# A change to a kernel

A Trainium2 kernel in Tile. Each change is traced through the code before it is run; then its result is given, and at the end why.

## The inputs

The reference program's inputs, by name, type and shape:

~~~text
x: float32 [128, 128, 256]
adj: int32 [128, 128, 128]
L0_gnn_weight: float32 [3, 256, 256]
L0_gnn_w_ih: float32 [768, 256]
L0_gnn_w_hh: float32 [768, 256]
L0_gnn_b_ih: float32 [768]
L0_gnn_b_hh: float32 [768]
L1_gnn_W: float32 [256, 256]
L1_gnn_a: float32 [1, 512]
~~~

## The kernel

This version passes the check below.

~~~python
from contextlib import ExitStack
import concourse.bass as bass
import concourse.tile as tile
from concourse import mybir
from concourse.masks import make_identity
from concourse._compat import with_exitstack
F32 = mybir.dt.float32
I32 = mybir.dt.int32
AF = mybir.ActivationFunctionType
ALU = mybir.AluOpType
AX = mybir.AxisListType
P = 128
D = 256
C = D // P
G = 4
T = G * P
H = T // 2
NL = 3
EPS = 1e-5
ALPHA = 0.2
BIG = 1e30
@with_exitstack
def preln_gnn_kernel(
    ctx: ExitStack,
    tc: tile.TileContext,
    x: bass.AP,
    adj: bass.AP,
    weight_t: bass.AP,
    w_ih_t: bass.AP,
    w_hh_t: bass.AP,
    b_ih: bass.AP,
    b_hh: bass.AP,
    gat_w: bass.AP,
    gat_w_t: bass.AP,
    gat_a: bass.AP,
    out: bass.AP,
):
    nc = tc.nc
    B = x.shape[0]
    NG = B // G
    const = ctx.enter_context(tc.tile_pool(name="const", bufs=1))
    io = ctx.enter_context(tc.tile_pool(name="io", bufs=6))
    ps_sum = ctx.enter_context(tc.tile_pool(name="ps_sum", bufs=1, space=bass.MemoryType.PSUM))
    ps_misc = ctx.enter_context(tc.tile_pool(name="ps_misc", bufs=3, space=bass.MemoryType.PSUM))
    def on_pe(instruction):
        tc.keep_in_program_order(instruction)
    put = on_pe
    def misc_bank(name):
        return ps_misc.tile([P, T], F32, tag="misc", name=name)
    gate_bank = misc_bank
    def load(g):
        xt = io.tile([P, G, D], F32, tag="xt", name=f"xt_{g}")
        nc.sync.dma_start(xt, x[g * G : (g + 1) * G].rearrange("b t d -> t b d"))
        at = io.tile([P, G, P], I32, tag="at", name=f"at_{g}", bufs=2)
        nc.sync.dma_start(at, adj[g * G : (g + 1) * G].rearrange("b s t -> s b t"))
        return xt, at
    loaded = {0: load(0)}
    setup = ExitStack()
    once = setup.enter_context(tc.tile_pool(name="once", bufs=1))
    ident = const.tile([P, P], F32, name="ident")
    make_identity(nc, ident)
    mhalf = const.tile([P, G], F32, name="mhalf")
    nc.gpsimd.memset(mhalf, -0.5)
    wih = once.tile([P, C, 3 * D], F32, name="wih")
    nc.sync.dma_start(wih, w_ih_t.rearrange("(c p) o -> p c o", p=P))
    wt = once.tile([P, NL, C, D], F32, name="wt")
    nc.sync.dma_start(
        wt.rearrange("p l c d -> p (l c) d"),
        weight_t.rearrange("l (c p) d -> p (l c) d", p=P),
    )
    whh = once.tile([P, C, 3 * D], F32, name="whh")
    nc.sync.dma_start(whh, w_hh_t.rearrange("(c p) o -> p c o", p=P))
    bih = const.tile([P, 3 * C], F32, name="bih")
    nc.sync.dma_start(bih, b_ih)
    bhh = const.tile([P, 3 * C], F32, name="bhh")
    nc.sync.dma_start(bhh, b_hh)
    gw = once.tile([P, C, D], F32, name="gw")
    nc.sync.dma_start(gw, gat_w.rearrange("(c p) f -> p c f", p=P))
    gwt = const.tile([P, C, D], F32, name="gwt")
    nc.sync.dma_start(gwt, gat_w_t.rearrange("(c p) o -> p c o", p=P))
    ga = const.tile([P, 2 * C], F32, name="ga")
    nc.sync.dma_start(ga, gat_a)
    brz = const.tile([P, 2 * C], F32, name="brz")
    nc.vector.tensor_add(brz, bih[:, 0 : 2 * C], bhh[:, 0 : 2 * C])
    nc.vector.tensor_scalar_mul(brz, brz, 0.5)
    bhn = const.tile([P, C], F32, name="bhn")
    nc.vector.tensor_scalar_mul(bhn, bhh[:, 2 * C : 3 * C], 0.5)
    wf = once.tile([P, NL, C, 3 * D], F32, name="wf")
    for l in range(NL):
        for c in range(C):
            for n in range(2):
                cols = slice(n * 3 * P, (n + 1) * 3 * P)
                pw = gate_bank(f"pw_{l}_{c}_{n}")
                for k in range(C):
                    on_pe(
                        nc.tensor.matmul(
                            pw[:, 0 : 3 * P],
                            wt[:, l, k, c * P : (c + 1) * P],
                            wih[:, k, cols],
                            start=(k == 0),
                            stop=(k == C - 1),
                        )
                    )
                nc.vector.tensor_copy(wf[:, l, c, cols], pw[:, 0 : 3 * P])
    S1, S2, S3, S4, N22, W11, W12 = range(7)
    def stationary_sums(w, name):
        s = const.tile([P, 3, 7, P], F32, name=f"s_{name}")
        v = w.rearrange("p k (g o m) -> p k g o m", g=3, o=2)
        eng = nc.gpsimd
        w11, w21 = v[:, 0, :, 0, :], v[:, 0, :, 1, :]
        w12, w22 = v[:, 1, :, 0, :], v[:, 1, :, 1, :]
        eng.tensor_tensor(s[:, :, S1, :], w21, w22, ALU.add)
        eng.tensor_tensor(s[:, :, S2, :], s[:, :, S1, :], w11, ALU.subtract)
        eng.tensor_tensor(s[:, :, S3, :], w11, w21, ALU.subtract)
        eng.tensor_tensor(s[:, :, S4, :], w12, s[:, :, S2, :], ALU.subtract)
        eng.tensor_scalar(s[:, :, N22, :], w22, -1.0, None, ALU.mult)
        nc.scalar.copy(s[:, :, W11, :], w11)
        nc.scalar.copy(s[:, :, W12, :], w12)
        return s
    s_hh = stationary_sums(whh, "hh")
    s_f = [stationary_sums(wf[:, l], f"f{l}") for l in range(NL)]
    zero = once.tile([P, T], F32, name="zero")
    nc.vector.memset(zero, 0.0)
    c1 = ps_sum.tile([P, 2, T], F32, name="c1")
    c2 = ps_sum.tile([P, 2, H], F32, name="c2")
    u = ps_sum.tile([P, 2, H], F32, name="u")
    m7 = ps_sum.tile([P, 2, H], F32, name="m7")
    for bank in (c1[:, 0, :], c1[:, 1, :], c2.rearrange("p g t -> p (g t)")):
        on_pe(nc.tensor.matmul(bank, ident, zero, start=True, stop=True))
    ab = once.tile([P, 2, C, P], F32, name="ab")
    nc.gpsimd.memset(ab, 1.0)
    wa = const.tile([P, 2, D], F32, name="wa")
    for i in range(2):
        pa = gate_bank(f"pa_{i}")
        for k in range(C):
            col = i * C + k
            nc.vector.tensor_scalar_mul(ab[:, i, k, :], ab[:, i, k, :], ga[:, col : col + 1])
            on_pe(
                nc.tensor.matmul(
                    pa[:, 0:D], ab[:, i, k, :], gw[:, k, :], start=(k == 0), stop=(k == C - 1)
                )
            )
        nc.vector.tensor_copy(wa[:, i, :], pa[:, 0:D])
    setup.close()
    work = ctx.enter_context(tc.tile_pool(name="work", bufs=2))
    gate = ctx.enter_context(tc.tile_pool(name="gate", bufs=2))
    small = ctx.enter_context(tc.tile_pool(name="small", bufs=4))
    PE, ACT, DVE, DVE2, POOL = "PE", "ACT", "DVE", "DVE2", "POOL"
    HOP = 0.15
    class Order:
        def __init__(self):
            self.free = dict.fromkeys((PE, ACT, DVE, POOL, "port"), 0.0)
            self.tasks = []
        def begin(self, engine, ready):
            start = max(self.free[DVE if engine == DVE2 else engine], ready + HOP)
            if engine in (DVE2, POOL):
                start = max(start, self.free["port"])
            return start
        def take(self, engine, length, ready):
            done = self.begin(engine, ready) + length
            self.free[DVE if engine == DVE2 else engine] = done
            if engine in (DVE2, POOL):
                self.free["port"] = done
            return done
        def add(self, rank, generator):
            task = [rank, generator, next(generator, None)]
            if task[2] is not None:
                self.tasks.append(task)
                self.tasks.sort(key=lambda t: t[0])
            return task
        def issue(self, task):
            done = self.take(*task[2])
            try:
                task[2] = task[1].send(done)
            except StopIteration:
                task[2] = None
                self.tasks.remove(task)
            return done
        def fill(self, until, close=()):
            while True:
                best = None
                for task in self.tasks:
                    engine, length, ready = task[2]
                    if engine == PE:
                        continue
                    start = self.begin(engine, ready)
                    late = start + length > until + 0.1 if engine[:3] in close else start >= until
                    if not late and (best is None or start < best[0] - 0.05):
                        best = start, task
                if best is None:
                    return
                self.issue(best[1])
        def matmuls(self, most):
            end = self.free[PE] + most
            while True:
                for task in self.tasks:
                    engine, length, ready = task[2]
                    if engine == PE and ready + HOP <= self.free[PE] + 0.05 and self.free[PE] < end:
                        self.issue(task)
                        break
                else:
                    return
        def finish(self, tasks):
            tasks = [t for t in tasks if t[2] is not None]
            while tasks:
                best = None
                for task in self.tasks:
                    engine, _, ready = task[2]
                    start = self.begin(engine, ready)
                    if engine == PE and start > self.free[PE] + 0.1 and task not in tasks:
                        continue
                    if best is None or start < best[0] - 0.05:
                        best = start, task
                self.issue(best[1])
                tasks = [t for t in tasks if t[2] is not None]
    order = Order()
    def norm_scales(src, ready, name):
        st = small.tile([P, G, 6], F32, tag="st", name=f"st_{name}")
        mv = small.tile([P, G, 2], F32, tag="mv", name=f"mv_{name}")
        for k in range(G):
            t = yield DVE, 0.31, ready
            put(nc.vector.bn_stats(st[:, k, :], src[:, k, :]))
            t = yield DVE, 0.1, t - HOP
            put(nc.vector.bn_aggr(mv[:, k, :], st[:, k, :]))
        t = yield DVE, 0.08, t - HOP
        ve = small.tile([P, G], F32, tag="ve", name=f"ve_{name}")
        put(nc.vector.tensor_scalar_add(ve, mv[:, :, 1], EPS))
        t = yield POOL, 1.05, t
        rstd = small.tile([P, G], F32, tag="rstd", name=f"rstd_{name}")
        put(nc.gpsimd.tensor_tensor(rstd, ve, mhalf, ALU.pow))
        t = yield POOL, 0.2, t - HOP
        nm = small.tile([P, G], F32, tag="nmean", name=f"nmean_{name}")
        put(nc.gpsimd.tensor_scalar(nm, mv[:, :, 0], -1.0, None, ALU.mult))
        t = yield POOL, 0.2, t - HOP
        nb = small.tile([P, G], F32, tag="nb", name=f"nb_{name}")
        put(nc.gpsimd.tensor_tensor(nb, nm, rstd, ALU.mult))
        return rstd, nb, t
    def norm_apply(src, rstd, nb, ready, name):
        h = None
        for k in range(G):
            t = yield ACT, 0.5, ready
            if h is None:
                h = work.tile([P, G, D], F32, tag="h", name=f"h_{name}", bufs=5)
            put(nc.scalar.activation(
                h[:, k, :], src[:, k, :], AF.Relu, bias=nb[:, k : k + 1], scale=rstd[:, k : k + 1]
            ))
        return h, t
    def columns_tile(tag, name):
        return work.tile(
            [P, C, T], F32, tag=tag, name=f"{tag}_{name}", bufs=6 if tag == "hT" else 2
        )
    T1, D1, T2, T4, T3 = range(5)
    def moving_sums(X, ready, name):
        yield DVE2, 0.36, ready
        t = work.tile([P, 5, H], F32, tag=f"t{name[0]}", name=f"t_{name}")
        put(nc.vector.tensor_tensor(t[:, T3, :], X[:, 1, H:T], X[:, 0, H:T], ALU.subtract))
        yield DVE2, 0.62, ready
        put(nc.vector.tensor_tensor(t[:, T1 : D1 + 1, :], X[:, :, H:T], X[:, :, 0:H], ALU.subtract))
        yield DVE2, 0.36, ready
        put(nc.vector.tensor_tensor(t[:, T2, :], X[:, 1, H:T], t[:, T1, :], ALU.subtract))
        done = yield DVE2, 0.36, ready
        put(nc.vector.tensor_tensor(t[:, T4, :], t[:, D1, :], t[:, T1, :], ALU.subtract))
        return t, done
    def to_columns(h, ready, name):
        banks = []
        for c in range(C):
            t = yield PE, 0.44, ready
            pt = misc_bank(f"pt_{name}_{c}")
            for k in range(G):
                put(nc.tensor.transpose(
                    pt[:, k * P : (k + 1) * P], h[:, k, c * P : (c + 1) * P], ident
                ))
            banks.append((pt, t))
        hT = None
        for c, (pt, t) in enumerate(banks):
            t = yield ACT, 0.57, t
            if hT is None:
                hT = columns_tile("hT", name)
            put(nc.scalar.copy(hT[:, c, :], pt))
        return hT, t
    def to_rows(hT, ready, name):
        banks = []
        for half in range(G // 2):
            t = yield PE, 0.44, ready
            pt = misc_bank(f"pr_{name}_{half}").rearrange("p (k d) -> p k d", d=D)
            for k in range(2):
                for c in range(C):
                    n = half * 2 + k
                    put(nc.tensor.transpose(
                        pt[:, k, c * P : (c + 1) * P], hT[:, c, n * P : (n + 1) * P], ident
                    ))
            banks.append((pt, t))
        return banks
    def rows(s, ready, name):
        banks = yield from to_rows(s.hT, ready, name)
        h = None
        for half, (pt, t) in enumerate(banks):
            t = yield ACT, 0.57, t
            if h is None:
                h = work.tile([P, G, D], F32, tag="h", name=f"h_{name}", bufs=5)
            put(nc.scalar.copy(h[:, half * 2 : half * 2 + 2, :], pt))
        return h, t
    def hidden_sums(s, ready, name):
        s.tH, s.tH_ready = yield from moving_sums(s.hT, ready, f"h_{name}")
    def gathered(h, A, ready, name):
        banks = []
        for c in range(C):
            t = yield PE, 0.9, ready
            pa = misc_bank(f"{name}_{c}")
            for k in range(G):
                put(nc.tensor.matmul(
                    pa[:, k * P : (k + 1) * P],
                    h[:, k, c * P : (c + 1) * P],
                    A[:, k, :],
                    start=True,
                    stop=True,
                ))
            banks.append((pa, t))
        return banks
    def inputs(s, ready):
        name = f"{s.g}_{s.l}"
        s.hidden = order.add(1, hidden_sums(s, ready, name))
        if s.l:
            s.h, ready = yield from rows(s, ready, name)
        banks = yield from gathered(s.h, s.A, ready, f"pa_{name}")
        aT = None
        for c, (pa, t) in enumerate(banks):
            t = yield ACT, 0.57, t
            if aT is None:
                aT = columns_tile("aT", name)
            put(nc.scalar.copy(aT[:, c, :], pa))
        s.aT = aT
        s.tA, s.operands_ready = yield from moving_sums(aT, t, f"a_{name}")
    def candidate(s, r, hn, v, ready):
        for o in (1, 0):
            s.v_ready[o] = yield DVE2, 0.62, ready[o]
            put(nc.vector.scalar_tensor_tensor(
                v[:, o, :], r[:, o, :], 1.0, hn[:, o, :], ALU.add, ALU.mult
            ))
    def state(s, o, old, new, v, z, d, ready):
        n = v[:, o, :]
        t = yield ACT, 0.66, ready
        put(nc.scalar.activation(n, n, AF.Tanh, bias=bih[:, 2 * C + o : 2 * C + o + 1], scale=1.0))
        t = yield DVE2, 0.62, t
        put(nc.vector.tensor_tensor(d[:, o, :], old[:, o, :], n, ALU.subtract))
        t = yield DVE2, 0.62, t - HOP
        put(nc.vector.scalar_tensor_tensor(
            d[:, o, :], z[:, o, :], 1.0, d[:, o, :], ALU.add, ALU.mult
        ))
        t = yield DVE2, 0.62, t - HOP
        put(nc.vector.scalar_tensor_tensor(new[:, o, :], d[:, o, :], 0.5, n, ALU.mult, ALU.add))
        s.halves.append(t)
        if len(s.halves) == C:
            s.hT = new
            s.l += 1
            if s.l < NL:
                s.task = order.add(1, inputs(s, max(s.halves)))
            else:
                order.add(2, epilogue(s, max(s.halves)))
    def gru_step(s, last):
        name = f"{s.g}_{s.l}"
        l, hT, aT, tH, tA = s.l, s.hT, s.aT, s.tH, s.tA
        def half(X, c, n):
            return X[:, c, n * H : (n + 1) * H]
        hid, given = (s_hh, hT, tH), (s_f[l], aT, tA)
        def product(gates, to, weight, raw, sums, ready=0.0, first=False, close=()):
            for q, (gate_no, ends) in enumerate(gates):
                for i, (S, X, t) in enumerate(ends):
                    put(nc.tensor.matmul(
                        to(q), S[:, gate_no, weight, :], half(X, *raw) if raw else t[:, sums, :],
                        start=first and q == 0 and i == 0, stop=(i == len(ends) - 1),
                        skip_group_check=True,
                    ))
            admit()
            done = order.take(PE, 1.3, ready)
            order.fill(done, close)
            order.matmuls(1.0)
            return done
        def blocks(no, gates):
            m = gate.tile([P, 2, H], F32, tag="m", name=f"m_{name}_{no}")
            c22 = gate.tile([P, 2, H], F32, tag="c22", name=f"c22_{name}_{no}")
            done = product(gates, lambda q: u[:, q, :], W11, (0, 0), None, banks["u"], True, (ACT,))
            t = order.take(ACT, 0.57, max(done, banks["c1"]))
            put(nc.scalar.copy(c1[:, :, 0:H], u))
            done = product(gates, lambda q: m7[:, q, :], S3, None, T3, 0.0, True, (ACT,))
            tm = order.take(ACT, 0.57, done)
            put(nc.scalar.copy(m, m7))
            done = product(gates, lambda q: u[:, q, :], S2, None, T2, t, False, (DVE,))
            t = order.take(DVE, 0.62, max(done, tm, banks["c2"]))
            put(nc.vector.tensor_tensor(c2, u, m, ALU.add))
            product(gates, lambda q: c1[:, q, 0:H], W12, (1, 0), None)
            done = product(gates, lambda q: u[:, q, :], S1, None, T1, t, False, (ACT,))
            t = order.take(ACT, 0.57, done)
            put(nc.scalar.copy(c1[:, :, H:T], u))
            order.fill(t, (DVE,))
            tc22 = banks["u"] = order.take(DVE, 0.62, t)
            put(nc.vector.tensor_tensor(c22, u, m, ALU.add))
            done = product(gates, lambda q: c2[:, q, :], N22, None, T4, 0.0, False, (ACT, DVE))
            yield c22, tc22, done
            done = product(
                gates, lambda q: c1[:, q, H:T], S4, (1, 1), None, t, False, (ACT, DVE)
            )
            yield c22, tc22, done
        phase = blocks(0, [(0, (hid, given)), (2, (hid,))])
        c22, t22, done = next(phase)
        r = gate.tile([P, C, T], F32, tag="r", name=f"r_{name}", bufs=1)
        hn = gate.tile([P, C, T], F32, tag="hn", name=f"hn_{name}", bufs=1)
        v = gate.tile([P, C, T], F32, tag="v", name=f"v_{name}")
        def reset(o, cols, src, length, ready):
            t = order.take(ACT, length, ready)
            put(nc.scalar.activation(
                r[:, o, cols], src, AF.Tanh, bias=brz[:, o : o + 1], scale=0.5
            ))
            return t
        def state_half(o, cols, src, length, ready):
            t = order.take(ACT, length, ready)
            put(nc.scalar.activation(
                hn[:, o, cols], src, AF.Identity, bias=bhn[:, o : o + 1], scale=0.5
            ))
            return t
        low, high, full = slice(0, H), slice(H, T), slice(0, T)
        reset(1, high, c22[:, 0, :], 0.38, t22)
        reset(1, low, c2[:, 0, :], 0.38, done)
        banks["c2"] = state_half(1, low, c2[:, 1, :], 0.38, done)
        _, _, done = next(phase)
        reset(0, full, c1[:, 0, :], 0.6, done)
        banks["c1"] = state_half(0, full, c1[:, 1, :], 0.6, done)
        t1 = state_half(1, high, c22[:, 1, :], 0.38, t22)
        s.v_ready = [0.0, 0.0]
        half_task = order.add(0, candidate(s, r, hn, v, (banks["c1"], t1)))
        phase = blocks(1, [(1, (hid, given)), (2, (given,))])
        c22, t22, done = next(phase)
        order.finish([half_task])
        order.finish(last)
        z = gate.tile([P, C, T], F32, tag="z", name=f"z_{name}", bufs=1)
        d = gate.tile([P, C, T], F32, tag="d", name=f"d_{name}", bufs=1)
        def update(o, cols, src, length, ready):
            t = order.take(ACT, length, ready)
            put(nc.scalar.activation(
                z[:, o, cols], src, AF.Tanh, bias=brz[:, C + o : C + o + 1], scale=0.5
            ))
            return t
        def add_half(o, cols, src, length, ready):
            t = order.take(DVE, length, max(ready, s.v_ready[o]))
            put(nc.vector.tensor_tensor(v[:, o, cols], v[:, o, cols], src, ALU.add))
            return t
        add_half(1, high, c22[:, 1, :], 0.38, t22)
        update(1, high, c22[:, 0, :], 0.38, t22)
        tv = add_half(1, low, c2[:, 1, :], 0.38, done)
        banks["c2"] = update(1, low, c2[:, 0, :], 0.38, tv)
        s.halves = []
        new = columns_tile("hT", name)
        first = order.add(0, state(s, 1, hT, new, v, z, d, tv))
        _, _, done = next(phase)
        t = update(0, full, c1[:, 0, :], 0.6, done)
        t = banks["c1"] = add_half(0, full, c1[:, 1, :], 0.62, t)
        return [first, order.add(0, state(s, 0, hT, new, v, z, d, t))]
    banks = dict.fromkeys(("u", "c1", "c2"), 0.0)
    class Group:
        def __init__(self, g):
            self.g, self.l = g, 0
            self.xt, self.at = loaded.pop(g) if g in loaded else load(g)
    def prologue(s, ready):
        g = s.g
        t = yield DVE, 0.36, ready
        s.A = work.tile([P, G, P], F32, tag="A", name=f"A_{g}", bufs=4)
        put(nc.vector.tensor_scalar(s.A, s.at, 0.0, None, ALU.not_equal))
        rstd, nb, t = yield from norm_scales(s.xt, ready, f"a{g}")
        s.h, t = yield from norm_apply(s.xt, rstd, nb, t, f"a{g}")
        s.hT, s.hT_ready = yield from to_columns(s.h, t, f"a{g}")
    def epilogue(s, ready):
        g = s.g
        x1 = s.xt
        banks = yield from to_rows(s.hT, ready, f"{g}_o")
        for half, (pt, t) in enumerate(banks):
            t = yield DVE, 0.62, t
            n = slice(half * 2, half * 2 + 2)
            put(nc.vector.tensor_add(x1[:, n, :], x1[:, n, :], pt))
        rstd, nb, t = yield from norm_scales(x1, t - HOP, f"b{g}")
        h, t = yield from norm_apply(x1, rstd, nb, t, f"b{g}")
        v = small.tile([P, 2, G], F32, tag="s", name=f"s_{g}")
        for i in (1, 0):
            for k in range(G):
                t = yield DVE2, 0.47, t
                junk = work.tile([P, D], F32, tag="junk", name=f"junk_{g}_{k}_{i}", bufs=1)
                put(nc.vector.scalar_tensor_tensor(
                    junk, h[:, k, :], 1.0, wa[:, i, :], ALU.mult, ALU.mult,
                    accum_out=v[:, i, k : k + 1],
                ))
        t = yield PE, 0.44, t
        p2 = misc_bank(f"ps2_{g}")
        for k in range(G):
            put(nc.tensor.transpose(
                p2[:, k * P : (k + 1) * P], v[:, 1, k : k + 1].to_broadcast([P, P]), ident
            ))
        ready = t
        e = None
        for k in range(G):
            t = yield ACT, 0.3, ready
            if e is None:
                e = work.tile([P, G, P], F32, tag="e", name=f"e_{g}")
            put(nc.scalar.activation(
                e[:, k, :], p2[:, k * P : (k + 1) * P], AF.Identity,
                bias=v[:, 0, k : k + 1], scale=1.0,
            ))
        le = e
        t = yield DVE2, 0.62, t
        put(nc.vector.scalar_tensor_tensor(le, e, ALPHA, e, ALU.mult, ALU.max))
        off_ready = yield DVE, 0.36, ready
        off = work.tile([P, G, P], F32, tag="off", name=f"off_{g}", bufs=1)
        put(nc.vector.tensor_scalar(off, s.A, -1.0, BIG, ALU.add, ALU.mult))
        live.remove(s)
        t = yield DVE2, 0.62, max(t, off_ready) - HOP
        put(nc.vector.tensor_tensor(le, le, off, ALU.add))
        t = yield DVE, 0.62, t - HOP
        nm = small.tile([P, G], F32, tag="nm", name=f"nm_{g}")
        put(nc.vector.tensor_reduce(nm, le, AX.X, ALU.max, negate=True))
        pr = le
        ready = t
        total = small.tile([P, G], F32, tag="total", name=f"total_{g}")
        for k in range(G):
            t = yield ACT, 0.5, ready
            put(nc.scalar.activation(
                pr[:, k, :], le[:, k, :], AF.Exp, bias=nm[:, k : k + 1], scale=1.0,
                accum_out=total[:, k : k + 1],
            ))
        ready = t
        t = yield PE, 0.44, ready
        pp = misc_bank(f"pp_{g}")
        for k in range(G):
            put(nc.tensor.transpose(pp[:, k * P : (k + 1) * P], pr[:, k, :], ident))
        t = yield ACT, 0.57, t
        prT = work.tile([P, G, P], F32, tag="prT", name=f"prT_{g}")
        put(nc.scalar.copy(prT.rearrange("p k s -> p (k s)"), pp))
        yield DVE, 0.1, ready
        inv = small.tile([P, G], F32, tag="inv", name=f"inv_{g}")
        put(nc.vector.reciprocal(inv, total))
        yield DVE, 0.1, ready
        rs = small.tile([P, G], F32, tag="rs", name=f"rs_{g}")
        put(nc.vector.scalar_tensor_tensor(rs, nm, BIG / 10, inv, ALU.is_lt, ALU.mult))
        banks = yield from gathered(h, prT, t, f"pq_{g}")
        hs = None
        for c, (pq, t) in enumerate(banks):
            t = yield ACT, 0.57, t
            if hs is None:
                hs = work.tile([P, C, T], F32, tag="hs", name=f"hs_{g}")
            put(nc.scalar.copy(hs[:, c, :], pq))
        ready = t
        for half in range(G // 2):
            t = yield PE, 1.73, ready
            po = misc_bank(f"po_{g}_{half}").rearrange("p (k d) -> p k d", d=D)
            for j in range(2):
                k = half * 2 + j
                for c in range(C):
                    put(nc.tensor.matmul(
                        po[:, j, :], hs[:, c, k * P : (k + 1) * P], gwt[:, c, :],
                        start=(c == 0), stop=(c == C - 1),
                    ))
            for j in range(2):
                k = half * 2 + j
                t2 = yield DVE, 0.4, t
                put(nc.vector.scalar_tensor_tensor(
                    x1[:, k, :], po[:, j, :], rs[:, k : k + 1], x1[:, k, :], ALU.mult, ALU.add
                ))
        nc.sync.dma_start(out[g * G : (g + 1) * G].rearrange("b t d -> t b d"), x1)
    pending = list(range(NG))
    waiting, live = [], []
    LIVE = 4
    def admit():
        if pending and not waiting and len(live) < LIVE:
            s = Group(pending.pop(0))
            live.append(s)
            s.prologue = order.add(3, prologue(s, order.free[PE] + 8.0 if s.g > 1 else 0.0))
            waiting.append(s)
    def enter():
        while pending and not waiting:
            order.finish([t for t in order.tasks if t[0] == 2][:1])
            admit()
        if not waiting:
            return None
        s = waiting.pop(0)
        order.finish([s.prologue])
        s.task = order.add(1, inputs(s, s.hT_ready))
        s.state = [s.task]
        admit()
        return s
    admit()
    lanes = [enter(), None]
    last = lanes[0].state
    turn = 0
    while lanes[0] or lanes[1]:
        me, other = turn % 2, (turn + 1) % 2
        turn += 1
        if lanes[other] is None:
            lanes[other] = enter()
        s = lanes[me]
        if s is None:
            continue
        order.finish(s.state)
        order.finish([s.task, s.hidden])
        at = max(s.operands_ready, s.tH_ready) - 1.3
        order.free[PE] = max(order.free[PE], at)
        final = s.l == NL - 1
        last = s.state = gru_step(s, last)
        if final:
            lanes[me] = None
    while order.tasks:
        order.finish(list(order.tasks))
_OUT = (128, 128, 256)
def kernel(x, adj, L0_gnn_weight, L0_gnn_w_ih, L0_gnn_w_hh, L0_gnn_b_ih, L0_gnn_b_hh, L1_gnn_W, L1_gnn_a):
    import numpy as np
    import concourse.bacc as bacc
    from concourse.bass_utils import run_bass_kernel_spmd
    def laid(a):
        return np.ascontiguousarray(a)
    arrays = {
        "in_x": laid(x),
        "in_adj": laid(adj),
        "in_weight_t": laid(np.asarray(L0_gnn_weight).transpose(0, 2, 1)),
        "in_w_ih_t": laid(np.asarray(L0_gnn_w_ih).T),
        "in_w_hh_t": laid(np.asarray(L0_gnn_w_hh).T),
        "in_b_ih": laid(np.asarray(L0_gnn_b_ih).reshape(-1, P).T),
        "in_b_hh": laid(np.asarray(L0_gnn_b_hh).reshape(-1, P).T),
        "in_gat_w": laid(L1_gnn_W),
        "in_gat_w_t": laid(np.asarray(L1_gnn_W).T),
        "in_gat_a": laid(np.asarray(L1_gnn_a).reshape(-1, P).T),
    }
    nc = bacc.Bacc("TRN2", target_bir_lowering=False, num_devices=1)
    args = [
        nc.dram_tensor(name, a.shape, mybir.dt.from_np(a.dtype), kind="ExternalInput").ap()
        for name, a in arrays.items()
    ]
    args.append(nc.dram_tensor("out_0", _OUT, F32, kind="ExternalOutput").ap())
    with tile.TileContext(nc) as tc:
        preln_gnn_kernel(tc, *args)
    r = run_bass_kernel_spmd(nc, [arrays], core_ids=[0])
    return r.results[0]["out_0"]
~~~

## The check

Each version is built for the chip and then run in the instruction-level simulator with its race detector on. The run must end, and the outputs must be finite and agree with the reference within bounds. A version can fail by a data race, a semaphore race, a deadlock, NaN or inf, wrong values, a read of memory that it has not written, or a refusal by the build. The simulator fills memory that was never written with NaN and refuses most reads of bytes that still belong to an earlier tile. Tile gives a tile its slot at its first write; tiles of one tag take their slots in the order in which the code first writes them, while other ready work may be reordered; a deadlock over slots is found when the kernel is built. The race detector takes semaphore waits and drains, with what follows from them, as order. Queue order serves between TensorE's matmuls and transposes, except in the row-tile case below; on another engine it does not order a compute instruction's write after an earlier compute instruction's read, whatever the distance. It also counts as data races, when nothing orders them, two engines on one PSUM bank and 32-partition quadrant, reads included; two matmuls from different row tiles of one tiling mode into one bank and quadrant; and two Pool instructions in which different Q7 cores both read or both write the same 16 partitions, the cores being counted from each operand's start partition. A wait on an engine's compute instruction covers its earlier compute instructions. Most reads of SBUF or PSUM bytes last written under another tensor's name are refused, padding included.

## Change 1, to the kernel above

~~~diff
--- before.py
+++ after.py
@@ -458,7 +458,7 @@
     banks = dict.fromkeys(("u", "c1", "c2"), 0.0)
     class Group:
         def __init__(self, g):
-            self.g, self.l = g, 0
+            self.g, self.l, self.entered = g, 0, False
             self.xt, self.at = loaded.pop(g) if g in loaded else load(g)
     def prologue(s, ready):
         g = s.g
@@ -468,6 +468,8 @@
         rstd, nb, t = yield from norm_scales(s.xt, ready, f"a{g}")
         s.h, t = yield from norm_apply(s.xt, rstd, nb, t, f"a{g}")
         s.hT, s.hT_ready = yield from to_columns(s.h, t, f"a{g}")
+        if s.entered:
+            s.task = order.add(1, inputs(s, s.hT_ready))
     def epilogue(s, ready):
         g = s.g
         x1 = s.xt
@@ -579,14 +581,16 @@
         if not waiting:
             return None
         s = waiting.pop(0)
-        order.finish([s.prologue])
-        s.task = order.add(1, inputs(s, s.hT_ready))
-        s.state = [s.task]
+        s.entered, s.state = True, [s.prologue]
+        if s.prologue[2] is None:
+            s.task = order.add(1, inputs(s, s.hT_ready))
+        s.prologue[0] = 1
+        order.tasks.sort(key=lambda t: t[0])
         admit()
         return s
     admit()
     lanes = [enter(), None]
-    last = lanes[0].state
+    last = []
     turn = 0
     while lanes[0] or lanes[1]:
         me, other = turn % 2, (turn + 1) % 2
~~~

### Trace

**Step 1. The diff, hunk by hunk.**
- `Group.__init__` gains the Python field `entered`. No memory is touched.
- `prologue` may now add the `inputs` task itself after `to_columns`. This moves the issue points of tags `misc`, `hT`, `aT`, `ta`, `th`.
- `enter` no longer drains the prologue. It sets `s.state = [s.prologue]`, lowers the rank to 1, sorts, and admits the next group. This affects `xt`, `at`, `A`, `h`, `hT`, `misc`.
- `last` starts as `[]`. It governs how `z`, `d` are interleaved.

No operand, shape or engine instruction is new. Only emission order changes.

**Step 2. Is `s.task` always set before it is used, and set once?**
The main loop runs `order.finish(s.state)` and then `order.finish([s.task, s.hidden])`.
- If the prologue is unfinished at `enter`, finishing it resumes the generator after its last yield. `s.entered` is true, so `s.task` is set before `StopIteration`.
- If it finished earlier, `s.entered` was false then, and `s.prologue[2] is None` makes `enter` add the task.

The two cases exclude each other. `s.hidden` is assigned in `inputs` before its first yield, and `add` calls `next`, so it exists when `add` returns. Closed by `if s.prologue[2] is None`.

**Step 3. Does adding a task from inside `send` corrupt the list?**
`issue` runs `send`, which appends and sorts, and then `self.tasks.remove(task)` runs. Lists with different generators compare unequal, so the right entry is removed. `matmuls` breaks straight after `issue`; `fill` and `finish` issue after their loops. No iterator survives the mutation.

**Step 4. Startup by hand, tag `at` with `bufs=2`.**
`admit()` makes g0. `enter()` pops it, sets rank 1 and admits g1. Turn 0 enters g1 and admits g2, so `load(2)` is emitted before any prologue instruction. `at_2` needs the slot of `at_0`, whose only reader, the write of `A_0`, is emitted later.

Can this close a cycle? The DMA of `at_2` is not passed to `put`, and `A_0` needs only `at_0`. A cycle would require `A_2` ahead of `A_0` on DVE. Tasks sort as g0 (1), g1 (1), g2 (3). Ready times are 0, 0 and `order.free[PE] + 8.0` = 8. `A_0` starts at 0.15. The statistics of g0 win ties until 2.15 and `ve` ends at 2.23. `A_1` follows at 2.23, and `A_2` cannot start before 8.15. No cycle forms.

For a middle g, g is admitted only after g-1 is popped, so g-2 has been entered and has rank 1 or a finished prologue. Its first DVE task has the earlier ready time and wins ties. The order `A_{g-2}`, `A_g` holds.

**Step 5. First trip continued, `misc` with 3 banks.**
The Pool chain of g0 ends at 3.83, and its four activations run from 3.98 to 5.98. Its transposes take PE from 6.13 to 7.01. An activation of g1 goes out at 6.06 and another at 6.56, then the copies of g0 end at 7.63 and 8.20. Two banks are outstanding, both read.

`inputs` of g0 is then added. `gathered` takes PE to 9.25 and 10.15. The first `pa` copy starts at 9.40, before a g1 transpose at 10.15. The second copy at 10.30 precedes g1's second transpose at 10.59. Three or fewer banks are unread here.

Could a fourth bank lock PE inside `gru_step`? That needs the reads that free the three held banks to sit on ACT or DVE behind something that depends on PE work from bank n on. `matmuls(1.0)` permits at most three 0.44 bank fills per product, and `fill` emits earlier ready copies. Before the change, inputs of g1 and the prologue of g2 already mixed in that window, so the number of competing tasks hardly grows. This is a timing argument, not a structural guard, and leaves some risk.

**Step 6. `A`, 4 slots.**
`admit` requires `len(live) < LIVE`, and `live.remove(s)` follows the `put` of the last reader, `off`. At most four `A` tiles are in use in program order, whatever the prologue timing.

**Step 7. `hT`, 6 slots.**
A group holds one, or two while `state` writes `new`. `order.finish(last)` precedes the writes to `new` of the next step, so only one group is doubled. Four live groups give five. An epilogue drops its tile in `to_rows`, before `live.remove`. Six suffice.

**Step 8. `h`, 5 slots.**
Each group holds at most one: the prologue's until `gathered`, a `rows` copy, or the epilogue's until `pq`. Four live groups plus one epilogue past `off` make five. A sixth would require every live group to hold one with two epilogues past `off`. Finishing lanes are a step apart, and a lane's `h` is dead once its inputs end. The deferred prologue changes when a group holds its tile, not how many it holds.

**Step 9. `th`, `ta`, `aT`, 2 slots each.**
Could three groups have `inputs` active? Only an entered group gets the task, and a lane is emptied only after `gru_step` has emitted all products. The rank-3 group has `entered` false, so its prologue ends without adding inputs. At most two groups hold these tiles.

**Step 10. `last = []` and single-slot gates.**
The first `gru_step` finishes nothing for `last`. Earlier that list held an already completed task. `r`, `hn`, `z`, `d` have no previous holder on this trip. Later trips use the returned state pair as before.

**Step 11. Can `enter` spin, and does the tail drain?**
With nothing waiting and four live, the live set is one lane, one finishing group and two others. Those two must be epilogues of rank 2, so `finish` has work. At g31 `pending` is empty, `enter` returns `None` later, and the final `while order.tasks` empties the rest.

**Step 12. Values and races.**
The inputs of a group are still created after both `hT` copies are emitted, so program-order data dependences remain intact. A rank change does not alter arithmetic. Tile still derives the waits from the tile accesses, and the written banks and engines are the same.

**Step 13. Weighing.**
No certain fault was found. The riskiest new access is the load into `at_2` emitted before the reader of `at_0`. It is closed by the ready time `order.free[PE] + 8.0` and the rank order, which put `A_0` first on DVE. The residual risk is a slot deadlock in `misc` or `h` from the altered interleaving. The forecast is a pass.

Verdict before the run: it passes the check (chance of passing: 82 in 100).

### Result

The version passed the check. It also gave the right result on a Trainium2 chip.

## Why change 1 passed

A near version deadlocked:

~~~text
DeadlockException: Deadlock detected!
Tile xt_6_2441 (needed by I-2442, InstDMACopy from kernel.py::53) is waiting for a slot of tag 'xt' of pool 'io' (bufs=6); all of that tag's slots are held by xt_0_67, xt_1_217, xt_2_221, xt_3_964, xt_4_1439, xt_5_1966.
Tile at_5_1968 (needed by I-1969, InstDMACopy from kernel.py::55) is waiting for a slot of tag 'at' of pool 'io' (bufs=2); all of that tag's slots are held by at_3_966, at_4_1441.
Tile t_h_0_1_534 (needed by I-535, InstTensorTensor from kernel.py::256) is waiting for a slot of tag 'th' of pool 'work' (bufs=2); all of that tag's slots are held by t_h_1_0_351, t_h_2_0_444.
[cut]
~~~

From that version to this one:

~~~diff
--- before.py
+++ after.py
@@ -459,5 +459,5 @@
     class Group:
         def __init__(self, g):
-            self.g, self.l = g, 0
+            self.g, self.l, self.entered = g, 0, False
             self.xt, self.at = loaded.pop(g) if g in loaded else load(g)
     def prologue(s, ready):
@@ -468,6 +468,7 @@
         rstd, nb, t = yield from norm_scales(s.xt, ready, f"a{g}")
         s.h, t = yield from norm_apply(s.xt, rstd, nb, t, f"a{g}")
-        s.hT, t = yield from to_columns(s.h, t, f"a{g}")
-        s.task = order.add(1, inputs(s, t))
+        s.hT, s.hT_ready = yield from to_columns(s.h, t, f"a{g}")
+        if s.entered:
+            s.task = order.add(1, inputs(s, s.hT_ready))
     def epilogue(s, ready):
         g = s.g
@@ -581,5 +582,8 @@
             return None
         s = waiting.pop(0)
-        s.prologue[0], s.state = 1, [s.prologue]
+        s.entered, s.state = True, [s.prologue]
+        if s.prologue[2] is None:
+            s.task = order.add(1, inputs(s, s.hT_ready))
+        s.prologue[0] = 1
         order.tasks.sort(key=lambda t: t[0])
         admit()
~~~

The easiest place to break is tag `th`, where the slack of tag `hT` (6 slots) is absent: `moving_sums` draws from `work` with `bufs=2`, one slot for each of the two lanes. `inputs` takes a `th` tile through `hidden_sums`, and after `moving_sums` has filled it only that group's `gru_step` reads it.

The near version ended every prologue with `s.task = order.add(1, inputs(s, t))`, so group 2 could write its sums while still without a lane. The message shows this: `t_h_0_1_534` waits while `t_h_1_0_351` and `t_h_2_0_444` hold both slots. The last readers of `t_h_2_0_444` are products that are emitted only after group 0 leaves its lane, and group 0 needs `t_h_0_1_534` for its next step. The other slot frees only after group 1's products. Likely, the write of `t_h_0_1` stands on DVE, kept in program order by `put`, ahead of a PSUM evacuation that those products need. The message does not print that pair. The waits of `xt_6_2441` and `at_5_1968` look like consequences; the list is cut.

This version adds inputs in the prologue only under `if s.entered:`, and otherwise in `enter` under `if s.prologue[2] is None:`. Only the groups in the two lanes can then hold `th`. The rule of slots comes from the code's `bufs=2` and the message.

The trace in hindsight. Step 9 decided it: it asked whether three groups could have `inputs` active and closed on `entered` being false, which is exactly what the near run shows going wrong. Step 2 supplied the other half, that the two places which add the task exclude each other. Step 13 named `at_2` as the riskiest access, while the near run points to `th`. The result settles the doubts left in step 5 (`misc`, closed only by a timing argument) and step 8 (`h`, counted without following all groups): neither deadlocks in this build. No step rested on left-out lines.

To carry over. When a change lets a generator queue its own successor, check that the successor's slot-holding tiles can be taken only by groups whose readers will be emitted without waiting for another group that still needs such a slot; here two `th` slots need at most two entered groups.
